# A change to a kernel

A Trainium2 kernel in raw Bass. Each change is traced through the code before it is run; then its result is given, and at the end why.

## The inputs

From the reference program:

~~~python
kernel_name = 'mk_seq_preln_d1_jaxref_r4_1eb070'
_drawn_inputs = setup_inputs
def setup_inputs(seed: int=0):
    np.random.seed(seed)
    _w = jnp.asarray
    def _L0_attn_setup():
        import jax, jax.numpy as jnp
        import numpy as np
        import math
        B, N, E, D = (4, 2048, 256, 64)
        key = jax.random.key(seed)
        kx, kq, kk, kv, ko = jax.random.split(key, 5)
        x = jax.random.normal(kx, (B, N, E), dtype=jnp.float32)
        wq = jnp.sign(jax.random.normal(kq, (D, E), dtype=jnp.float32)) / math.sqrt(E)
        wk = jnp.sign(jax.random.normal(kk, (D, E), dtype=jnp.float32)) / math.sqrt(E)
        wv = jnp.sign(jax.random.normal(kv, (D, E), dtype=jnp.float32)) / math.sqrt(E)
        wo = jnp.sign(jax.random.normal(ko, (E, D), dtype=jnp.float32)) / math.sqrt(D)
        return {'x': x, 'wq': wq, 'wk': wk, 'wv': wv, 'wo': wo}
    _L0_attn_in = _L0_attn_setup()
    def _L0_ffn_setup():
        import jax, jax.numpy as jnp
        import numpy as np
        from jax import lax
        H = 256
        E = 8
        E_MLP = E - 4
        TOP_K = 2
        I = 128
        KC = 4
        SHARED_SCALE = 1.0
        key = jax.random.key(seed)
        ks = jax.random.split(key, 8)
        B, S = (4, 1024)
        s_h = 1.0 / np.sqrt(H)
        s_i = 1.0 / np.sqrt(I)
        return {'hidden_states': jax.random.normal(ks[0], (B, S, H), dtype=jnp.float32), 'Wr': jax.random.normal(ks[1], (H, E), dtype=jnp.float32) * s_h, 'router_bias': jnp.zeros((E,), dtype=jnp.float32), 'Wg': jax.random.normal(ks[2], (E_MLP, H, I), dtype=jnp.float32) * s_h, 'Wu': jax.random.normal(ks[3], (E_MLP, H, I), dtype=jnp.float32) * s_h, 'Wd': jax.random.normal(ks[4], (E_MLP, I, H), dtype=jnp.float32) * s_i, 'conv_w': jax.random.normal(ks[5], (KC, 1, H), dtype=jnp.float32) * (1.0 / np.sqrt(KC)), 'conv_b': jnp.zeros((H,), dtype=jnp.float32)}
    _L0_ffn_in = _L0_ffn_setup()
    _d = {'L0_attn_x': _L0_attn_in['x'], 'L0_attn_wq': _L0_attn_in['wq'], 'L0_attn_wk': _L0_attn_in['wk'], 'L0_attn_wv': _L0_attn_in['wv'], 'L0_attn_wo': _L0_attn_in['wo'], 'L0_ffn_Wr': _L0_ffn_in['Wr'], 'L0_ffn_router_bias': _L0_ffn_in['router_bias'], 'L0_ffn_Wg': _L0_ffn_in['Wg'], 'L0_ffn_Wu': _L0_ffn_in['Wu'], 'L0_ffn_Wd': _L0_ffn_in['Wd'], 'L0_ffn_conv_w': _L0_ffn_in['conv_w'], 'L0_ffn_conv_b': _L0_ffn_in['conv_b']}
    _x0 = _d['L0_attn_x']
    _d['L0_attn_x'] = jax.random.normal(jax.random.fold_in(jax.random.key(seed), 1), (8, 2048, 256), dtype=_x0.dtype)
    del _x0
    return _d
def setup_inputs(seed=0):
    import zlib
    import numpy as np
    out = dict(_drawn_inputs(seed))
    spreads = {'L0_ffn_router_bias': (0.0, 0.8), 'L0_ffn_conv_b': (0.0, 0.8)}
    factors = {'L0_ffn_Wr': 8.0,
     'L0_ffn_Wg': 8.0,
     'L0_ffn_Wu': 8.0,
     'L0_ffn_Wd': 8.0,
     'L0_ffn_conv_w': 8.0}
    for name, (base, spread) in spreads.items():
        noise = np.random.default_rng([zlib.crc32(name.encode()), seed]).standard_normal(out[name].shape)
        drawn = base * np.exp(spread * noise) if base else spread * noise
        out[name] = jnp.asarray(drawn.astype(out[name].dtype))
    for name, factor in factors.items():
        out[name] = (out[name] * factor).astype(out[name].dtype)
    return out
~~~

## The kernel

This version passes the check below. Parts that the changes do not touch are left out, as marked.

~~~python
import math
from contextlib import ExitStack
import concourse.bass as bass
from concourse import mybir
F32 = mybir.dt.float32
F32R = mybir.dt.float32r
U32 = mybir.dt.uint32
ALU = mybir.AluOpType
ACT = mybir.ActivationFunctionType
AXX = mybir.AxisListType.X
P = 128
LAG = {"I": -1, "L": 0, "A": 1, "X": 4, "B": 5, "R": 6, "C": 7, "Y": 8}
UNROLL = 4
EPS_LN = 1e-5
EPS_W = 1e-9
class Step:
    def __init__(self, r, s, groups):
        self.r, self.s, self.groups = r, s, groups
    def on(self, stage):
        return 0 <= UNROLL * self.r + self.s - LAG[stage] < self.groups
    def was_on(self, stage):
        return 0 <= UNROLL * self.r + self.s - 1 - LAG[stage] < self.groups
    def later(self, stage, n):
        return UNROLL * self.r + self.s - LAG[stage] >= n
    def first(self, stage):
        return (self.s - LAG[stage]) % UNROLL == 0
    def last(self, stage):
        return (self.s - LAG[stage]) % UNROLL == UNROLL - 1
    def group(self, stage):
        return UNROLL * self.r + (self.s - LAG[stage])
    def slot(self, stage, n):
        return (self.s - LAG[stage]) % n
    def before(self, stage, per=1, extra=0):
        n = UNROLL * self.r + self.s - LAG[stage]
        return per * min(max(n, 0), self.groups) + extra
    def uses(self, stage, n, per=1, extra=0):
        k = (self.s - LAG[stage]) // n
        return self.r * (UNROLL // n * per) + (k * per + extra)
    def chains(self, per=1, extra=0):
        k = (self.s - LAG["B"] - 1) // UNROLL + 1
        return per * min(max(self.r + k, 0), self.groups // UNROLL) + extra
    def chain(self):
        return self.first("B") and self.on("B")
GU_BANK = [k % 3 for k in range(8)]
def program(nc, x, wq, wkT, wvT, woT, wr, rbias, wg, wu, wd, convwb, cw_rows, out):
    T, H = x.shape
    D = wq.shape[0]
    NE = wr.shape[1]
    EM, _, I = wg.shape
    KC = convwb.shape[1] - 1
    HC = H // P
    TG = 4
    GT = TG * P
    NG = T // GT
    SCALE = math.sqrt(3.0 / D)
    assert D == 64 and I == P and HC == 2 and NG % UNROLL == 0
    ROUNDS = (NG + max(LAG.values())) // UNROLL
    x_rows = x.rearrange("(n p) f -> p n f", p=P)
    out_rows = out.rearrange("(n p) f -> p n f", p=P)
    ctx = ExitStack()
    with ctx:
        def sb(name, shape, dt=F32):
            return ctx.enter_context(nc.sbuf_tensor(name, shape, dt))
        def bank(name):
            return ctx.enter_context(nc.psum_tensor(name, [P, 512], F32))
        def sem(name):
            return ctx.enter_context(nc.semaphore(name))
        wq_sb = sb("wq_sb", [D, H])
        wkT_sb = sb("wkT_sb", [P, HC, D])
        wvT_sb = sb("wvT_sb", [P, HC, D])
        woT_sb = sb("woT_sb", [D, H])
        wr_sb = sb("wr_sb", [P, HC, NE])
        wgu_hi = sb("wgu_hi", [P, 2, EM, HC, I], F32R)
        wgu_lo = sb("wgu_lo", [P, 2, EM, HC, I], F32R)
        wd_hi = sb("wd_hi", [P, EM, H], F32R)
        wd_lo = sb("wd_lo", [P, EM, H], F32R)
        conv_w = sb("conv_w", [P, HC, KC + 1])
        bias8 = sb("bias8", [P, NE])
        ident = sb("ident", [P, P])
        iota_u = sb("iota_u", [P, NE], U32)
        iota_f = sb("iota_f", [P, NE])
        eps_ln = sb("eps_ln", [P, TG])
        zero4 = sb("zero4", [P, TG])
        half_neg = sb("half_neg", [P, TG])
        inv_e = sb("inv_e", [P, TG * NE])
        xa = sb("xa", [P, 2, TG, H])
        stats1 = sb("stats1", [P, TG, 6])
# ... lines 88 to 91 left out
        xn = sb("xn", [P, 2, TG, H])
        xnT_hi = sb("xnT_hi", [P, 4, HC, GT], F32R)
        xnT_lo = sb("xnT_lo", [P, 4, HC, GT], F32R)
        gram = sb("gram", [P, 4, P])
        p1 = sb("p1", [P, HC, D])
        et = sb("et", [D, D])
        ff = sb("ff", [D, H])
        m_hi = sb("m_hi", [P, HC, H], F32R)
        m_lo = sb("m_lo", [P, HC, H], F32R)
        acc = sb("acc", [P, 4, TG, H])
        stats2 = sb("stats2", [P, TG, 6])
        mv2 = sb("mv2", [P, TG, 2])
        negm2 = sb("negm2", [P, TG])
        rstd2 = sb("rstd2", [P, TG])
        shift2 = sb("shift2", [P, TG])
        x2 = sb("x2", [P, 2, TG, H])
        PAD = KC - 1
        x2T = sb("x2T", [P, 2, HC, PAD + GT])
        x2T_hi = sb("x2T_hi", [P, 2, HC, GT], F32R)
        x2T_lo = sb("x2T_lo", [P, 2, HC, GT], F32R)
        logits = sb("logits", [P, TG * NE])
        enx = sb("enx", [P, TG * NE])
        den = sb("den", [P, TG * NE])
        score = sb("score", [P, TG, NE])
        biased = sb("biased", [P, TG, NE])
        top8 = sb("top8", [P, TG, 8])
        idx8 = sb("idx8", [P, TG, 8], U32)
        idxf = sb("idxf", [P, TG, 2])
        hot = sb("hot", [P, 2, TG, NE])
        chosen = sb("chosen", [P, TG, NE])
        raw = sb("raw", [P, TG, NE])
        wsum = sb("wsum", [P, TG])
        wsum_eps = sb("wsum_eps", [P, TG])
        winv = sb("winv", [P, TG])
        cw = sb("cw", [P, 2, NE, TG])
        coef = sb("coef", [P, 2, TG])
        cwT = sb("cwT", [EM * TG, P])
        cwb = sb("cwb", [P, 2, EM, GT])
        gate = sb("gate", [P, 2, GT])
        hid = sb("hid", [P, 2, GT])
        hid_hi = sb("hid_hi", [P, 2, GT], F32R)
        hid_lo = sb("hid_lo", [P, 2, GT], F32R)
# ... lines 134 to 139 left out
        ps_gram = bank("ps_gram")
        ps_gu = [bank(f"ps_gu{k}") for k in range(3)]
        ps_y = [bank(f"ps_y{h}") for h in range(2)]
        ps_sh = [bank(f"ps_sh{k}") for k in range(2)]
# ... lines 144 to 167 left out
        f_done, f_out = sem("f_done"), sem("f_out")
# ... lines 169 to 173 left out
        x1_ready = sem("x1_ready")
        stat2 = sem("stat2")
        aggr2 = sem("aggr2")
        veps2 = sem("veps2")
        rstd2_ready = sem("rstd2_ready")
        shift2_ready = sem("shift2_ready")
        x2_ready = sem("x2_ready")
        x2T_done = sem("x2T_done")
        x2T_ready = sem("x2T_ready")
        x2Thi_ready = sem("x2Thi_ready")
        x2Tlo_ready = sem("x2Tlo_ready")
        halo_ready = sem("halo_ready")
        router_done = sem("router_done")
        logits_ready = sem("logits_ready")
        enx_ready = sem("enx_ready")
        rt = sem("rt")
        cw_ready = sem("cw_ready")
        cwT_done = sem("cwT_done")
        cwT_ready = sem("cwT_ready")
        gu_done = sem("gu_done")
        gate_ready = sem("gate_ready")
        gatew_ready = sem("gatew_ready")
        hid_ready = sem("hid_ready")
        hidhi_ready = sem("hidhi_ready")
        hidlo_ready = [sem(f"hidlo_ready{k}") for k in range(2)]
        down_done = sem("down_done")
# ... lines 200 to 207 left out
        CT = HC * PAD
        N_LOADS = 7 + 2 * EM + 1
        NSPLIT = 3
        def steps(body):
            for r in range(ROUNDS):
                for s in range(UNROLL):
                    body(Step(r, s, NG))
        block = ctx.enter_context(nc.Block())
        @block.sync
        def _(sp):
            def load_x(st):
                if st.later("I", 2):
                    sp.wait_ge(xn_ready, st.before("I", TG, -TG))
                sp.dma_start(xa[:, st.slot("I", 2)], x_rows[:, bass.ds(st.group("I") * TG, TG), :])\
                    .then_inc(xa_loaded[st.slot("I", 2)], 16)
# ... lines 223 to 227 left out
            sp.dma_start(woT_sb[:, :], woT).then_inc(w_loaded, 16)
            sp.dma_start(wr_sb[:, :, :], wr.rearrange("(c p) e -> p c e", p=P)).then_inc(w_loaded, 16)
            sp.dma_start(conv_w[:, :, :], convwb.rearrange("(c p) k -> p c k", p=P)).then_inc(w_loaded, 16)
            sp.dma_start(bias8[:, :], rbias.partition_broadcast(P)).then_inc(w_loaded, 16)
# ... lines 232 to 267 left out
        def _(pe):
            def three(dst, a_hi, a_lo, b_hi, b_lo, start, stop):
                nc.tensor.matmul(dst, a_hi, b_hi, start=start, stop=False, skip_group_check=True)
                nc.tensor.matmul(dst, a_hi, b_lo, start=False, stop=False, skip_group_check=True)
                return nc.tensor.matmul(dst, a_lo, b_hi, start=False, stop=stop, skip_group_check=True)
            def gate_up(st, k):
                e, w = divmod(k, 2)
                q = st.slot("C", 2)
                if k == 0:
                    pe.wait_ge(x2Tlo_ready, st.before("C", HC, HC))
                if k >= 3:
                    ke, kw = divmod(k - 3, 2)
                    pe.wait_ge((gate_ready, hid_ready)[kw], st.before("C", EM, ke + 1))
                else:
                    ke, kw = divmod((6, 7, 5)[k], 2)
                    if st.later("C", 1):
                        pe.wait_ge((gate_ready, hid_ready)[kw], st.before("C", EM, ke + 1 - EM))
                for c in range(HC):
                    last = three(ps_gu[GU_BANK[k]][:, :], wgu_hi[:, w, e, c], wgu_lo[:, w, e, c],
                                 x2T_hi[:, q, c], x2T_lo[:, q, c], c == 0, c == HC - 1)
                last.then_inc(gu_done, 1)
            def down(st, stage, e):
                pe.wait_ge(hidlo_ready[e % 2], st.before(stage, EM // 2, e // 2 + 1))
                q = e % 2
                for h in range(2):
                    for k in range(2):
                        tok = slice((2 * h + k) * P, (2 * h + k + 1) * P)
                        last = three(ps_y[h][:, k * H:(k + 1) * H], hid_hi[:, q, tok], hid_lo[:, q, tok],
                                     wd_hi[:, e], wd_lo[:, e], False, e == EM - 1)
                    if h == 0 and e == EM - 1:
                        last.then_inc(y_done, 1)
                last.then_inc(down_done, 1)
            def conv_transpose(st):
                pe.wait_ge(conv_ready, st.before("C", CT, CT))
                if st.later("C", 1):
                    pe.wait_ge(out_ready, st.before("C", 2))
                for h in range(2):
                    for k in range(2):
                        t = 2 * h + k
                        for c in range(HC):
                            at = k * H + c * P
                            last = nc.tensor.matmul(ps_y[h][:, at:at + P], conv[:, c, t * P:(t + 1) * P],
                                                    ident[:, :], is_transpose=True, start=(at == 0), stop=False,
                                                    skip_group_check=True)
                last.then_inc(conv_moved, 1)
            def gram_matrix(st):
                pe.wait_ge(xn_ready, st.before("A", TG, TG))
# ... lines 315 to 317 left out
                for t in range(TG):
# ... lines 319 to 322 left out
                    last = nc.tensor.matmul(ps_gram[:, H:H + P], xn[:, q, t, P:H], xn[:, q, t, P:H],
                                            start=False, stop=stop, skip_group_check=True)
                last.then_inc(gram_done, 1)
            def xn_transpose(st, c):
                pe.wait_ge(xn_ready, st.before("A", TG, TG))
                if c == 1 and st.on("R"):
                    pe.wait_ge(cwT_ready, st.before("R", 1, 1))
                elif st.on("B"):
                    pe.wait_ge(x1_ready, st.before("B", 2, 2 - c))
                elif st.later("A", 1):
                    pe.wait_ge(xnTlo_ready, st.before("A", HC, c - 1))
                for t in range(TG):
                    last = nc.tensor.transpose(ps_sh[c][:, t * P:(t + 1) * P],
                                               xn[:, st.slot("A", 2), t, c * P:(c + 1) * P], ident[:, :])
                last.then_inc(xnT_done, 1)
            def x2_transpose(st, c):
                if st.was_on("A"):
                    pe.wait_ge(xnTlo_ready, st.before("A", HC, c - 1))
                elif c == 0:
                    pe.wait_ge(x1_ready, st.before("B", 2))
                else:
                    pe.wait_ge(cwT_ready, st.before("R"))
                for t in range(TG):
                    if c == 0:
                        pe.wait_ge(x2_ready, st.before("R", TG, t + 1))
                    last = nc.tensor.transpose(ps_sh[c][:, t * P:(t + 1) * P],
                                               x2[:, st.slot("R", 2), t, c * P:(c + 1) * P], ident[:, :])
                last.then_inc(x2T_done, 1)
            def router(st):
                pe.wait_ge(x2T_ready, st.before("R", HC, HC))
                pe.wait_ge(x2Tlo_ready, st.before("R", HC, 1))
                b, q = ps_sh[0], st.slot("R", 2)
                for t in range(TG):
                    for c in range(HC):
                        last = nc.tensor.matmul(b[:, t * NE:(t + 1) * NE],
                                                x2T[:, q, c, PAD + t * P:PAD + (t + 1) * P], wr_sb[:, c],
                                                start=(c == 0), stop=(c == HC - 1))
                last.then_inc(router_done, 1)
            def attention(st, h):
                if h == 0 and st.chain():
                    pe.wait_ge(mlo_out, st.chains(1, 1))
                if h == 0 and st.on("R"):
                    pe.wait_ge(x2Tlo_ready, st.before("R", HC, HC))
                elif h == 0:
                    pe.wait_ge(xnTlo_ready, st.before("A", HC))
                elif st.on("R"):
                    pe.wait_ge(logits_ready, st.before("R", 1, 1))
                else:
                    pe.wait_ge(xnTlo_ready, st.before("A", HC, -1))
                if h == 0:
                    pe.wait_ge(xnTlo_ready, st.before("B", HC, HC))
                b, q = ps_sh[1 - h], st.slot("B", 4)
                for k in range(2):
                    tok = slice((2 * h + k) * P, (2 * h + k + 1) * P)
                    for c in range(HC):
                        last = three(b[:, k * H:(k + 1) * H], xnT_hi[:, q, c, tok], xnT_lo[:, q, c, tok],
                                     m_hi[:, c], m_lo[:, c], c == 0, c == HC - 1)
                last.then_inc(attn_done, 1)
            def weights_transpose(st):
                pe.wait_ge(cw_ready, st.before("R", 1, 1))
                if st.on("B"):
                    pe.wait_ge(x1_ready, st.before("B", 2, 1))
                else:
                    pe.wait_ge(x2Tlo_ready, st.before("R", HC, HC))
                nc.tensor.transpose(ps_sh[1][0:EM * TG, 0:P],
                                    cw[:, st.slot("R", 2), 0:EM].rearrange("p e t -> p (e t)"), ident[:, :])\
                    .then_inc(cwT_done, 1)
            def chain_gramT(st):
                pe.wait_ge(gram_out, st.chains(1, 1))
                nc.tensor.transpose(ps_gram[:, 0:P], gram[:, 1], ident[:, :]).then_inc(gramT_done, 1)
            def chain_p1(st):
                pe.wait_ge(gramT_out, st.chains(1, 1))
                for m, blocks in enumerate((((0, 0), (3, 1)), ((1, 0), (2, 1)))):
                    for n, (b, c) in enumerate(blocks):
                        last = nc.tensor.matmul(ps_gram[:, m * D:(m + 1) * D], gram[:, b], wvT_sb[:, c],
                                                start=(n == 0), stop=(n == len(blocks) - 1))
                last.then_inc(p1_done, 1)
            def chain_et(st):
                pe.wait_ge(p1_out, st.chains(1, 1))
                for c in range(HC):
                    last = nc.tensor.matmul(ps_gram[0:D, 0:D], p1[:, c], wkT_sb[:, c], start=(c == 0),
                                            stop=(c == HC - 1))
                last.then_inc(et_done, 1)
            def chain_f(st):
                nc.tensor.matmul(ps_gram[0:D, 0:H], et[:, :], woT_sb[:, :], start=True, stop=True).then_inc(f_done, 1)
            def chain_m(st):
                pe.wait_ge(f_out, st.chains(1, 1))
                for c in range(HC):
                    last = nc.tensor.matmul(ps_gram[:, c * H:(c + 1) * H], wq_sb[:, c * P:(c + 1) * P], ff[:, :],
                                            start=True, stop=True)
                last.then_inc(m_done, 1)
            pe.wait_ge(ident_ready, 1)
            def body(st):
# ... lines 416 to 428 left out
                if m_on:
                    chain_gramT(st)
                if r_on:
                    x2_transpose(st, 1)
                if m_on:
                    chain_p1(st)
                if c_on:
                    gate_up(st, 2)
                if m_on:
                    chain_et(st)
                if r_on:
                    router(st)
                if m_on:
                    pe.wait_ge(et_out, st.chains(1, 1))
                if c_on:
                    gate_up(st, 3)
                if m_on:
                    chain_f(st)
                if c_on:
                    gate_up(st, 4)
                if m_on:
                    chain_m(st)
                if c_on:
                    conv_transpose(st)
                    down(st, "C", 0)
                if b_on and not m_on:
                    attention(st, 0)
                if c_on:
                    gate_up(st, 5)
# ... lines 458 to 480 left out
        def _(act):
            def copy(dst, src, scale=1.0):
                return nc.scalar.activation(dst, src, ACT.Copy, scale=scale)
            def silu(st, e):
                act.wait_ge(gu_done, st.before("C", 2 * EM, 2 * e + 1))
                if st.later("C", 1) or e > 1:
                    act.wait_ge(hid_ready, st.before("C", EM, e - 1))
                nc.scalar.activation(gate[:, e % 2], ps_gu[GU_BANK[2 * e]][:, :], ACT.Silu)\
                    .then_inc(gate_ready, 1)
            def hid_high(st, e):
                act.wait_ge(hid_ready, st.before("C", EM, e + 1))
                if st.later("C", 1) or e > 1:
                    act.wait_ge(down_done, st.before("C", EM, e - 1))
                copy(hid_hi[:, e % 2], hid[:, e % 2]).then_inc(hidhi_ready, 1)
            def x2T_out(st, c):
                act.wait_ge(x2T_done, st.before("R", HC, c + 1))
                q = st.slot("R", 2)
                if c == 0:
                    if st.later("R", 1):
                        act.wait_ge(halo_ready, st.before("R"))
                    if st.later("R", 2):
                        act.wait_ge(conv_ready, st.before("R", CT, -CT))
                        act.wait_ge(gu_done, st.before("R", 2 * EM, -2 * EM))
                copy(x2T[:, q, c, PAD:PAD + GT], ps_sh[c][:, :]).then_inc(x2T_ready, 1)
                copy(x2T_hi[:, q, c], ps_sh[c][:, :]).then_inc(x2Thi_ready, 1)
            def chain_copy(st, done, count, pairs, out_sem, scale=1.0):
                act.wait_ge(done, count)
                for dst, src in pairs:
                    copy(dst, src, scale).then_inc(out_sem, 1)
            def split_weights():
                act.wait_ge(w_loaded, 16 * N_LOADS)
                copy(wgu_hi[:, 0].rearrange("p e c i -> p (e c i)"), wg_st.rearrange("p e c i -> p (e c i)"))\
                    .then_inc(whi_ready, 1)
                copy(wgu_hi[:, 1].rearrange("p e c i -> p (e c i)"), wu_st.rearrange("p e c i -> p (e c i)"))\
                    .then_inc(whi_ready, 1)
                copy(wd_hi[:, :, :], wd_st).then_inc(whi_ready, 1)
            def xnT_high(st, c):
                act.wait_ge(xnT_done, st.before("A", HC, c + 1))
                copy(xnT_hi[:, st.slot("A", 4), c], ps_sh[c][:, :]).then_inc(xnThi_ready, 1)
            def norm1(st):
                q = st.slot("L", 2)
                act.wait_ge(shift1_ready, st.before("L", 1, 1))
                if st.later("L", 2):
                    act.wait_ge(gram_done, st.before("L", 1, -1))
                    act.wait_ge(xnT_done, st.before("L", HC, -HC))
                for t in range(TG):
                    nc.scalar.activation(xn[:, q, t], xa[:, q, t], ACT.Identity, bias=shift1[:, t:t + 1],
                                         scale=rstd1[:, t:t + 1]).then_inc(xn_ready, 1)
            def norm2(st):
                q = st.slot("B", 2)
                act.wait_ge(shift2_ready, st.before("B", 1, 1))
                if st.later("B", 2):
                    act.wait_ge(relu_added, st.before("B", 1, -1))
                    act.wait_ge(x2T_done, st.before("B", HC, -HC))
                for t in range(TG):
                    nc.scalar.activation(x2[:, q, t], acc[:, st.slot("B", 4), t], ACT.Identity,
                                         bias=shift2[:, t:t + 1], scale=rstd2[:, t:t + 1]).then_inc(x2_ready, 1)
            def body(st):
# ... lines 539 to 544 left out
                if c_on:
                    silu(st, 0)
                if r_on:
                    x2T_out(st, 0)
                if m_on:
                    chain_copy(st, gramT_done, st.chains(1, 1),
                               [(gram[:, 3], ps_gram[:, 0:P])], gramT_out)
                if r_on:
                    x2T_out(st, 1)
                if m_on:
                    chain_copy(st, p1_done, st.chains(1, 1),
                               [(p1[:, :, :], ps_gram[:, 0:HC * D].rearrange("p (c d) -> p c d", c=HC))], p1_out)
                if c_on:
                    silu(st, 1)
                if m_on:
                    chain_copy(st, et_done, st.chains(1, 1), [(et[:, :], ps_gram[0:D, 0:D])], et_out)
                if r_on:
                    act.wait_ge(router_done, st.before("R", 1, 1))
                    if st.later("R", 1):
                        act.wait_ge(enx_ready, st.before("R"))
                    copy(logits[:, :], ps_sh[0][:, 0:TG * NE]).then_inc(logits_ready, 1)
                if m_on:
                    chain_copy(st, f_done, st.chains(1, 1), [(ff[:, :], ps_gram[0:D, 0:H])], f_out, SCALE)
                if c_on:
                    hid_high(st, 0)
                if m_on:
                    chain_copy(st, m_done, st.chains(1, 1),
                               [(m_hi[:, :, :], ps_gram[:, :].rearrange("p (c n) -> p c n", c=HC))], mhi_out)
                if c_on:
                    silu(st, 2)
                    q = st.slot("C", 2)
                    for t in range(TG):
                        act.wait_ge(ident_added, st.before("C", TG, t + 1))
                        nc.scalar.activation(x2[:, q, t], x2[:, q, t], ACT.Relu, scale=cw[:, q, EM + 3, t:t + 1])\
                            .then_inc(relu_ready, 1)
                    hid_high(st, 1)
                if r_on:
                    q = st.slot("R", 2)
                    act.wait_ge(x2T_ready, st.before("R", HC, HC))
                    if st.later("R", 1):
                        act.wait_ge(conv_moved, st.before("R"))
                    for c in range(HC):
                        nc.scalar.activation(conv[:, c], x2T[:, q, c, PAD:PAD + GT], ACT.Identity,
                                             bias=conv_w[:, c, KC:KC + 1], scale=conv_w[:, c, PAD:PAD + 1])\
                            .then_inc(tap_ready, 1)
# ... lines 590 to 594 left out
                if r_on:
                    act.wait_ge(cwT_done, st.before("R", 1, 1))
                    if st.later("R", 1):
                        act.wait_ge(cw_stored, st.before("R", 16))
                    copy(cwT[:, :], ps_sh[1][0:EM * TG, 0:P]).then_inc(cwT_ready, 1)
                if st.on("A") and r_on:
                    xnT_high(st, 0)
# ... lines 602 to 609 left out
        def _(dve):
            v = nc.vector
            def turn(sem, count):
                dve.wait_ge(sem, count)
                v.tensor_copy(tick[:, :], iota_f[0:1, 0:1])
            def hidden(st, e):
                dve.wait_ge(gatew_ready, st.before("C", EM, e + 1))
                dve.wait_ge(gu_done, st.before("C", 2 * EM, 2 * e + 2))
                if st.later("C", 1) or e > 1:
                    dve.wait_ge(hidlo_ready[e % 2], st.before("C", EM // 2, e // 2))
                v.tensor_tensor(hid[:, e % 2], ps_gu[GU_BANK[2 * e + 1]][:, :], gate[:, e % 2], ALU.mult)\
                    .then_inc(hid_ready, 1)
            def hid_low(st, e):
                dve.wait_ge(hidhi_ready, st.before("C", EM, e + 1))
                v.tensor_tensor(hid_lo[:, 0], hid[:, 0], hid_hi[:, 0].bitcast(F32), ALU.subtract)\
                    .then_inc(hidlo_ready[0], 1)
            def conv_tap(st, n):
                q, k = st.slot("C", 2), PAD - 1 - n
                for c in range(HC):
                    if n == 0:
                        dve.wait_ge(tap_ready, st.before("C", HC, c + 1))
                    else:
                        dve.wait_ge(conv_ready, st.before("C", CT, HC * (n - 1) + c + 1))
                    v.scalar_tensor_tensor(conv[:, c], x2T[:, q, c, k:k + GT], conv_w[:, c, k:k + 1],
                                           conv[:, c], ALU.mult, ALU.add).then_inc(conv_ready, 1)
            def norm1_stats(st):
                q = st.slot("L", 2)
                dve.wait_ge(xa_loaded[q], st.uses("L", 2, 16, 16))
                if st.later("L", 1):
                    dve.wait_ge(shift1_ready, st.before("L"))
                for t in range(TG):
                    v.bn_stats(stats1[:, t], xa[:, q, t]).then_inc(stat1, 1)
                turn(stat1, st.before("L", TG, TG))
                for t in range(TG):
                    v.bn_aggr(mv1[:, t], stats1[:, t]).then_inc(aggr1, 1)
            def residual(st, h):
                q = st.slot("B", 4)
                dve.wait_ge(attn_done, st.before("B", 2, h + 1))
                if h == 0:
                    dve.wait_ge(acc_loaded[q], st.uses("B", 4, 16, 16))
                two = acc[:, q, 2 * h:2 * h + 2].rearrange("p t n -> p (t n)")
                v.tensor_tensor(two, ps_sh[1 - h][:, :], two, ALU.add).then_inc(x1_ready, 1)
            def norm2_stats(st):
                dve.wait_ge(x1_ready, st.before("B", 2, 2))
                if st.later("B", 1):
                    dve.wait_ge(shift2_ready, st.before("B"))
                for t in range(TG):
                    v.bn_stats(stats2[:, t], acc[:, st.slot("B", 4), t]).then_inc(stat2, 1)
                turn(stat2, st.before("B", TG, TG))
                for t in range(TG):
                    v.bn_aggr(mv2[:, t], stats2[:, t]).then_inc(aggr2, 1)
            RT = 12 + 2 * TG
            def flat(t):
                return t.rearrange("p t e -> p (t e)")
            def route(st):
                q = st.slot("R", 2)
                issued = [0]
                def after():
                    dve.wait_ge(rt, st.before("R", RT, issued[0]))
                def done(ins):
                    issued[0] += 1
                    ins.then_inc(rt, 1)
                dve.wait_ge(enx_ready, st.before("R", 1, 1))
                done(v.tensor_scalar(den[:, :], enx[:, :], 1.0, None, ALU.add))
                after()
# ... lines 675 to 700 left out
                after()
                if st.later("R", 2):
                    dve.wait_ge(relu_ready, st.before("R", TG, -TG))
                    dve.wait_ge(cwT_done, st.before("R", 1, -1))
                v.tensor_tensor(cw[:, q].rearrange("p e t -> p t e"), raw[:, :, :],
                                winv[:, :].unsqueeze(2).broadcast_to([P, TG, NE]), ALU.mult).then_inc(cw_ready, 1)
                dve.wait_ge(cw_ready, st.before("R", 1, 1))
                done(v.tensor_tensor(coef[:, q], cw[:, q, EM], cw[:, q, EM + 2], ALU.add))
                assert issued[0] == RT
            def x2T_low(st, c):
                q = st.slot("R", 2)
                dve.wait_ge(x2Thi_ready, st.before("R", HC, c + 1))
                v.tensor_tensor(x2T_lo[:, q, c], ps_sh[c][:, :], x2T_hi[:, q, c].bitcast(F32), ALU.subtract)\
                    .then_inc(x2Tlo_ready, 1)
            def split_weights():
                dve.wait_ge(w_loaded, 16 * N_LOADS)
                dve.wait_ge(whi_ready, NSPLIT)
                for hi, lo, full in ((wgu_hi[:, 0].rearrange("p e c i -> p (e c i)"),
                                      wgu_lo[:, 0].rearrange("p e c i -> p (e c i)"),
                                      wg_st.rearrange("p e c i -> p (e c i)")),
                                     (wgu_hi[:, 1].rearrange("p e c i -> p (e c i)"),
                                      wgu_lo[:, 1].rearrange("p e c i -> p (e c i)"),
                                      wu_st.rearrange("p e c i -> p (e c i)")),
                                     (wd_hi[:, :, :], wd_lo[:, :, :], wd_st)):
                    v.tensor_tensor(lo, full, hi.bitcast(F32), ALU.subtract).then_inc(wlo_ready, 1)
            def output(st, h):
                k = st.slot("Y", 4)
                if h == 0:
                    dve.wait_ge(y_done, st.before("Y", 1, 1))
                else:
                    dve.wait_ge(down_done, st.before("Y", EM, EM))
                dve.wait_ge(relu_added, st.before("Y", 1, 1))
                two = acc[:, k, 2 * h:2 * h + 2].rearrange("p t n -> p (t n)")
                v.tensor_tensor(two, ps_y[h][:, :], two, ALU.add).then_inc(out_ready, 1)
            def body(st):
                c_on, y_on, r_on, b_on, m_on = st.on("C"), st.on("Y"), st.on("R"), st.on("B"), st.chain()
                if st.group("L") == LAG["B"]:
                    split_weights()
                if r_on:
                    q = st.slot("R", 2)
                    if st.later("R", 1):
                        dve.wait_ge(x2T_ready, st.before("R", HC))
                    if st.later("R", 2):
                        dve.wait_ge(conv_ready, st.before("R", CT, -CT))
                    if st.first("R"):
                        v.memset(x2T[:, q, :, 0:PAD], 0.0).then_inc(halo_ready, 1)
                    else:
                        v.tensor_copy(x2T[:, q, :, 0:PAD], x2T[:, 1 - q, :, GT:GT + PAD]).then_inc(halo_ready, 1)
                if c_on:
                    dve.wait_ge(halo_ready, st.before("C", 1, 1))
                    conv_tap(st, 0)
                if st.on("L"):
                    norm1_stats(st)
                if r_on:
                    x2T_low(st, 0)
                if c_on:
                    conv_tap(st, 1)
                if r_on:
                    x2T_low(st, 1)
                if y_on:
                    output(st, 0)
                    output(st, 1)
                if c_on:
                    hidden(st, 0)
                    conv_tap(st, 2)
                    hid_low(st, 0)
                    hidden(st, 1)
                    q = st.slot("C", 2)
                    dve.wait_ge(rt, st.before("C", RT, RT))
                    for t in range(TG):
                        a = acc[:, st.slot("C", 4), t]
                        v.scalar_tensor_tensor(a, x2[:, q, t], coef[:, q, t:t + 1], a, ALU.mult, ALU.add)\
                            .then_inc(ident_added, 1)
                if m_on:
                    dve.wait_ge(mhi_out, st.chains(1, 1))
                    v.tensor_tensor(m_lo[:, :, :], ps_gram[:, :].rearrange("p (c n) -> p c n", c=HC),
                                    m_hi[:, :, :].bitcast(F32), ALU.subtract).then_inc(mlo_out, 1)
                if c_on:
                    dve.wait_ge(relu_ready, st.before("C", TG, TG))
                    k = st.slot("C", 4)
                    v.tensor_tensor(acc[:, k], acc[:, k], x2[:, st.slot("C", 2)], ALU.add).then_inc(relu_added, 1)
                    hidden(st, 2)
                if r_on and c_on:
# ... lines 784 to 794 left out
                if st.on("A"):
                    for c in range(HC):
                        q = st.slot("A", 4)
                        if not r_on:
                            dve.wait_ge(xnT_done, st.before("A", HC, c + 1))
                            v.tensor_copy(xnT_hi[:, q, c], ps_sh[c][:, :]).then_inc(xnThi_ready, 1)
                        dve.wait_ge(xnThi_ready, st.before("A", HC, c + 1))
                        v.tensor_tensor(xnT_lo[:, q, c], ps_sh[c][:, :], xnT_hi[:, q, c].bitcast(F32), ALU.subtract)\
                            .then_inc(xnTlo_ready, 1)
            dve.wait_ge(iota_ready, 1)
            v.tensor_copy(iota_f[:, :], iota_u[:, :]).then_inc(iotaf_ready, 1)
            dve.wait_ge(iotaf_ready, 1)
            steps(body)
        @block.gpsimd
        def _(pool):
            g = nc.gpsimd
            g.memset(ident[:, :], 0.0).then_inc(zeroed, 1)
            pool.wait_ge(zeroed, 1)
            g.affine_select(out=ident[:, :], in_=ident[:, :], compare_op=ALU.not_equal, fill=1.0, base=0,
                            pattern=[[-1, P]], channel_multiplier=1).then_inc(ident_ready, 1)
            g.iota(iota_u[:, :], pattern=[[1, NE]], base=0, channel_multiplier=0).then_inc(iota_ready, 1)
            g.memset(half_neg[:, :], -0.5).then_inc(const_ready, 1)
            g.memset(inv_e[:, :], math.exp(-1.0)).then_inc(const_ready, 1)
            g.memset(eps_ln[:, :], EPS_LN).then_inc(const_ready, 1)
            g.memset(zero4[:, :], 0.0).then_inc(const_ready, 1)
            pool.wait_ge(const_ready, 4)
            def norm_factors(mv, negm, rstd, shift, aggr, aggr_n, veps, veps_n, rstd_ready, rstd_n, ready):
                pool.wait_ge(aggr, aggr_n)
                g.tensor_tensor(mv[:, :, 1], mv[:, :, 1], eps_ln[:, :], ALU.add).then_inc(veps, 1)
                g.tensor_tensor(negm[:, :], zero4[:, :], mv[:, :, 0], ALU.subtract).then_inc(veps, 1)
                pool.wait_ge(veps, veps_n)
                g.tensor_tensor(rstd[:, :], mv[:, :, 1], half_neg[:, :], ALU.pow).then_inc(rstd_ready, 1)
                pool.wait_ge(rstd_ready, rstd_n)
                g.tensor_tensor(shift[:, :], negm[:, :], rstd[:, :], ALU.mult).then_inc(ready, 1)
            def norm1_factors(st):
                if st.on("L"):
                    if st.later("L", 1):
                        pool.wait_ge(xn_ready, st.before("L", TG))
                    norm_factors(mv1, negm1, rstd1, shift1, aggr1, st.before("L", TG, TG), veps1,
                                 st.before("L", 2, 2), rstd1_ready, st.before("L", 1, 1), shift1_ready)
            def gate_weight(st, e):
                q = st.slot("C", 2)
                if e == 0:
                    pool.wait_ge(cwb_loaded[q], st.uses("C", 2, 16, 16))
                pool.wait_ge(gate_ready, st.before("C", EM, e + 1))
                g.tensor_tensor(gate[:, e % 2], gate[:, e % 2], cwb[:, q, e], ALU.mult).then_inc(gatew_ready, 1)
            def hid_low(st, e):
                pool.wait_ge(hidhi_ready, st.before("C", EM, e + 1))
                g.tensor_tensor(hid_lo[:, 1], hid[:, 1], hid_hi[:, 1].bitcast(F32), ALU.subtract)\
                    .then_inc(hidlo_ready[1], 1)
            def body(st):
                c_on, r_on = st.on("C"), st.on("R")
                if not c_on:
                    norm1_factors(st)
                if c_on:
                    gate_weight(st, 0)
                    gate_weight(st, 1)
                if r_on:
                    pool.wait_ge(logits_ready, st.before("R", 1, 1))
                    g.tensor_tensor(enx[:, :], inv_e[:, :], logits[:, :], ALU.pow).then_inc(enx_ready, 1)
                if c_on:
                    gate_weight(st, 2)
                    hid_low(st, 1)
                    norm1_factors(st)
                    gate_weight(st, 3)
                if st.on("B"):
                    if st.later("B", 1):
                        pool.wait_ge(x2_ready, st.before("B", TG))
                    norm_factors(mv2, negm2, rstd2, shift2, aggr2, st.before("B", TG, TG), veps2,
                                 st.before("B", 2, 2), rstd2_ready, st.before("B", 1, 1), shift2_ready)
                if c_on:
                    hid_low(st, 3)
            steps(body)
def kernel(**inputs):
    import numpy as np
    import concourse.bacc as bacc
    from concourse.bass_utils import run_bass_kernel_spmd as run
    nc = bacc.Bacc("TRN2", target_bir_lowering=False, num_devices=1)
    a = {k.split("_", 1)[1]: np.asarray(v) for k, v in inputs.items()}
    B, N, H = a["attn_x"].shape
    KC = a["ffn_conv_w"].shape[0]
    EM = a["ffn_Wg"].shape[0]
# ... lines 877 to 890 left out
    for name, v in laid_out.items():
        v = np.ascontiguousarray(v)
        arrays[f"in_{name}"] = v
        args.append(nc.dram_tensor(f"in_{name}", v.shape, mybir.dt.from_np(v.dtype), kind="ExternalInput").ap())
    group = 4 * P
    args.append(nc.dram_tensor("cw_rows", (B * N // group, EM, group), F32, kind="Internal").ap())
    args.append(nc.dram_tensor("out_0", (B * N, H), F32, kind="ExternalOutput").ap())
# ... lines 898 to 901 left out
~~~

## The check

Each version is built for the chip and then run in the instruction-level simulator with its race detector on. The run must end, and the outputs must be finite and agree with the reference within bounds. A version can fail by a data race, a semaphore race, a deadlock, NaN or inf, wrong values, a read of memory that it has not written, or a refusal by the build. The simulator fills memory that was never written with NaN and refuses most reads of bytes that still belong to an earlier tile.

## Change 1, to the kernel above

~~~diff
--- before.py
+++ after.py
@@ -70,6 +70,7 @@
         wvT_sb = sb("wvT_sb", [P, HC, D])
         woT_sb = sb("woT_sb", [D, H])
         wr_sb = sb("wr_sb", [P, HC, NE])
+        wr2 = sb("wr2", [P, HC, P], F32R)
         wgu_hi = sb("wgu_hi", [P, 2, EM, HC, I], F32R)
         wgu_lo = sb("wgu_lo", [P, 2, EM, HC, I], F32R)
         wd_hi = sb("wd_hi", [P, EM, H], F32R)
@@ -109,7 +110,9 @@
         x2T = sb("x2T", [P, 2, HC, PAD + GT])
         x2T_hi = sb("x2T_hi", [P, 2, HC, GT], F32R)
         x2T_lo = sb("x2T_lo", [P, 2, HC, GT], F32R)
-        logits = sb("logits", [P, TG * NE])
+        logitsT = sb("logitsT", [P, GT])
+        parts = sb("parts", [P, TG, 2 * NE])
+        logits = sb("logits", [P, TG, NE])
         enx = sb("enx", [P, TG * NE])
         den = sb("den", [P, TG * NE])
         score = sb("score", [P, TG, NE])
@@ -183,7 +186,11 @@
         x2Thi_ready = sem("x2Thi_ready")
         x2Tlo_ready = sem("x2Tlo_ready")
         halo_ready = sem("halo_ready")
+        wr_zeroed, wrhi_out, wrlo_out = sem("wr_zeroed"), sem("wrhi_out"), sem("wrlo_out")
         router_done = sem("router_done")
+        logitsT_ready = sem("logitsT_ready")
+        parts_done = sem("parts_done")
+        parts_ready = sem("parts_ready")
         logits_ready = sem("logits_ready")
         enx_ready = sem("enx_ready")
         rt = sem("rt")
@@ -349,15 +356,24 @@
                                                x2[:, st.slot("R", 2), t, c * P:(c + 1) * P], ident[:, :])
                 last.then_inc(x2T_done, 1)
             def router(st):
-                pe.wait_ge(x2T_ready, st.before("R", HC, HC))
-                pe.wait_ge(x2Tlo_ready, st.before("R", HC, 1))
+                if st.before("R") == 0:
+                    pe.wait_ge(wrlo_out, 1)
                 b, q = ps_sh[0], st.slot("R", 2)
-                for t in range(TG):
+                for half, x2T_half in enumerate((x2T_hi, x2T_lo)):
+                    if half == 0:
+                        pe.wait_ge(x2Tlo_ready, st.before("R", HC, 1))
+                    else:
+                        pe.wait_ge(x2Tlo_ready, st.before("R", HC, HC))
                     for c in range(HC):
-                        last = nc.tensor.matmul(b[:, t * NE:(t + 1) * NE],
-                                                x2T[:, q, c, PAD + t * P:PAD + (t + 1) * P], wr_sb[:, c],
-                                                start=(c == 0), stop=(c == HC - 1))
+                        last = nc.tensor.matmul(b[:, :], wr2[:, c], x2T_half[:, q, c], start=(half == 0 and c == 0),
+                                                stop=(half == 1 and c == HC - 1), skip_group_check=True)
                 last.then_inc(router_done, 1)
+            def logits_transpose(st):
+                pe.wait_ge(logitsT_ready, st.before("R", 1, 1))
+                for t in range(TG):
+                    last = nc.tensor.transpose(ps_sh[0][:, t * P:(t + 1) * P], logitsT[:, t * P:(t + 1) * P],
+                                               ident[:, :])
+                last.then_inc(parts_done, 1)
             def attention(st, h):
                 if h == 0 and st.chain():
                     pe.wait_ge(mlo_out, st.chains(1, 1))
@@ -366,7 +382,7 @@
                 elif h == 0:
                     pe.wait_ge(xnTlo_ready, st.before("A", HC))
                 elif st.on("R"):
-                    pe.wait_ge(logits_ready, st.before("R", 1, 1))
+                    pe.wait_ge(parts_ready, st.before("R", 1, 1))
                 else:
                     pe.wait_ge(xnTlo_ready, st.before("A", HC, -1))
                 if h == 0:
@@ -442,6 +458,8 @@
                     pe.wait_ge(et_out, st.chains(1, 1))
                 if c_on:
                     gate_up(st, 3)
+                if r_on:
+                    logits_transpose(st)
                 if m_on:
                     chain_f(st)
                 if c_on:
@@ -509,6 +527,8 @@
                     copy(dst, src, scale).then_inc(out_sem, 1)
             def split_weights():
                 act.wait_ge(w_loaded, 16 * N_LOADS)
+                act.wait_ge(wr_zeroed, 1)
+                copy(wr2[:, :, 0:NE], wr_sb[:, :, :]).then_inc(wrhi_out, 1)
                 copy(wgu_hi[:, 0].rearrange("p e c i -> p (e c i)"), wg_st.rearrange("p e c i -> p (e c i)"))\
                     .then_inc(whi_ready, 1)
                 copy(wgu_hi[:, 1].rearrange("p e c i -> p (e c i)"), wu_st.rearrange("p e c i -> p (e c i)"))\
@@ -560,11 +580,15 @@
                     chain_copy(st, et_done, st.chains(1, 1), [(et[:, :], ps_gram[0:D, 0:D])], et_out)
                 if r_on:
                     act.wait_ge(router_done, st.before("R", 1, 1))
+                    copy(logitsT[:, :], ps_sh[0][:, :]).then_inc(logitsT_ready, 1)
+                if m_on:
+                    chain_copy(st, f_done, st.chains(1, 1), [(ff[:, :], ps_gram[0:D, 0:H])], f_out, SCALE)
+                if r_on:
+                    act.wait_ge(parts_done, st.before("R", 1, 1))
                     if st.later("R", 1):
-                        act.wait_ge(enx_ready, st.before("R"))
-                    copy(logits[:, :], ps_sh[0][:, 0:TG * NE]).then_inc(logits_ready, 1)
-                if m_on:
-                    chain_copy(st, f_done, st.chains(1, 1), [(ff[:, :], ps_gram[0:D, 0:H])], f_out, SCALE)
+                        act.wait_ge(logits_ready, st.before("R"))
+                    copy(parts[:, :, :], ps_sh[0][:, :].rearrange("p (t n) -> p t n", t=TG)[:, :, 0:2 * NE])\
+                        .then_inc(parts_ready, 1)
                 if c_on:
                     hid_high(st, 0)
                 if m_on:
@@ -714,6 +738,9 @@
                     .then_inc(x2Tlo_ready, 1)
             def split_weights():
                 dve.wait_ge(w_loaded, 16 * N_LOADS)
+                dve.wait_ge(wrhi_out, 1)
+                v.tensor_tensor(wr2[:, :, NE:2 * NE], wr_sb[:, :, :], wr2[:, :, 0:NE].bitcast(F32), ALU.subtract)\
+                    .then_inc(wrlo_out, 1)
                 dve.wait_ge(whi_ready, NSPLIT)
                 for hi, lo, full in ((wgu_hi[:, 0].rearrange("p e c i -> p (e c i)"),
                                       wgu_lo[:, 0].rearrange("p e c i -> p (e c i)"),
@@ -753,10 +780,9 @@
                     norm1_stats(st)
                 if r_on:
                     x2T_low(st, 0)
+                    x2T_low(st, 1)
                 if c_on:
                     conv_tap(st, 1)
-                if r_on:
-                    x2T_low(st, 1)
                 if y_on:
                     output(st, 0)
                     output(st, 1)
@@ -813,6 +839,7 @@
             g.affine_select(out=ident[:, :], in_=ident[:, :], compare_op=ALU.not_equal, fill=1.0, base=0,
                             pattern=[[-1, P]], channel_multiplier=1).then_inc(ident_ready, 1)
             g.iota(iota_u[:, :], pattern=[[1, NE]], base=0, channel_multiplier=0).then_inc(iota_ready, 1)
+            g.memset(wr2[:, :, :], 0.0).then_inc(wr_zeroed, 1)
             g.memset(half_neg[:, :], -0.5).then_inc(const_ready, 1)
             g.memset(inv_e[:, :], math.exp(-1.0)).then_inc(const_ready, 1)
             g.memset(eps_ln[:, :], EPS_LN).then_inc(const_ready, 1)
@@ -850,8 +877,14 @@
                     gate_weight(st, 0)
                     gate_weight(st, 1)
                 if r_on:
+                    pool.wait_ge(parts_ready, st.before("R", 1, 1))
+                    if st.later("R", 1):
+                        pool.wait_ge(enx_ready, st.before("R"))
+                    g.tensor_tensor(logits[:, :, :], parts[:, :, 0:NE], parts[:, :, NE:2 * NE], ALU.add)\
+                        .then_inc(logits_ready, 1)
                     pool.wait_ge(logits_ready, st.before("R", 1, 1))
-                    g.tensor_tensor(enx[:, :], inv_e[:, :], logits[:, :], ALU.pow).then_inc(enx_ready, 1)
+                    g.tensor_tensor(enx[:, :], inv_e[:, :], logits[:, :, :].rearrange("p t e -> p (t e)"), ALU.pow)\
+                        .then_inc(enx_ready, 1)
                 if c_on:
                     gate_weight(st, 2)
                     hid_low(st, 1)
~~~

### Trace

1. Hunks in order.
 - New `wr2` [128, 2, 128] F32R, 1 KiB a partition.
 - `logits` becomes [P, TG, NE]; new `logitsT` [P, 512] (2 KiB) and `parts` [P, 4, 16] (256 B).
 - Semaphores `wr_zeroed`, `wrhi_out`, `wrlo_out`, `logitsT_ready`, `parts_done`, `parts_ready`.
 - `router`: drops the `x2T_ready` wait and the fp32 product; multiplies `wr2[:, c]` with `x2T_hi`, then `x2T_lo`, into all of `ps_sh[0]`. New `logits_transpose` on `ps_sh[0]`.
 - `attention` with h = 1 waits on `parts_ready`.
 - PE body: `logits_transpose` after `gate_up(st, 3)`.
 - ACT: the hi copy into `wr2`; copies of `logitsT` and `parts` around the f copy.
 - DVE: the lo half of `wr2`; `x2T_low(st, 1)` moves ahead of `conv_tap(st, 1)`.
 - Pool: memset of `wr2`; the add into `logits`; `pow` on the reshaped view.

2. Space and shapes. Growth is about 3.3 KiB a partition; some allocations are left out, so no total can be formed. `wr2[:, c]` is a 128 by 128 stationary operand and `x2T_half[:, q, c]` a 128 by 512 moving one, so the output is 128 by 512 fp32, exactly one 2 KiB bank. Columns 0:8 of `wr2` are hi, 8:16 lo and the rest zero, so output rows 0:16 carry the two partial logits. The Pool add has both operands in SBUF (`parts`), so GpSimd does not touch PSUM. A Pool memset of an F32R view is new here; the Trainium skill does not say that it is refused, and Pool already writes F32R in its `hid_low`.

3. Who fills `wr2` before the first read? Pool memset increments `wr_zeroed`; ACT runs `act.wait_ge(wr_zeroed, 1)`, copies hi, increments `wrhi_out`; DVE waits `wrhi_out` and writes lo with `wrlo_out`. The DVE call comes at `st.group("L") == LAG["B"]`, step 5. The PE waits `wrlo_out` at `st.before("R") == 0`, which for the first router is step 6. That chain orders memset, hi, lo and read.

4. Accumulation flags. The start flag is set at half 0, c 0 only, and clears the bank's written bits on all four quadrants; the other three matmuls add to the same 512 columns, and stop falls at half 1, c 1. The sum is hi·x_hi + hi·x_lo plus the lo rows' products, complete after the add of `parts`. Arithmetic holds.

5. Router reads on the first trip: step 6, r = 1, s = 2, R group 0, slot q = 0, HC = 2. For half 0 the PE runs `pe.wait_ge(x2Tlo_ready, st.before("R", HC, 1))`, that is `x2Tlo_ready` >= 1. It then runs the inner loop `for c in range(HC)` with `x2T_half = x2T_hi`: it reads `x2T_hi[:, 0, 0]` and next `x2T_hi[:, 0, 1]`. The wait for `x2Tlo_ready` >= 2 comes only at half 1.

6. Does count 1 cover chunk 1 of `x2T_hi`? The first increment is from `x2T_low(st, 0)` on DVE, which waits `x2Thi_ready` >= 1, the increment of ACT's `x2T_out(st, 0)`. Chunk 1 is written by `copy(x2T_hi[:, q, c], ps_sh[c][:, :]).then_inc(x2Thi_ready, 1)` in `x2T_out(st, 1)`, which raises `x2Thi_ready` to 2. Only `x2T_low(st, 1)` waits for 2, and its own increment is the second of `x2Tlo_ready`. So the wait at half 0 proves nothing about chunk 1.

7. Might another PE wait between the transpose and the router cover it? At step 6 m_on is false, since `first("B")` needs s = 1, so `chain_p1` and `chain_et` are absent. `c_on` is false (lag 7), so `gate_up(st, 2)` is absent too. Printed PE order is `x2_transpose(st, 1)` then `router(st)`. The transpose's own waits look back at earlier consumers of `ps_sh[1]`, and the ACT copy has to come after this very transpose. The removed line `pe.wait_ge(x2T_ready, st.before("R", HC, HC))` used to require ACT to have reached the x2T copy of chunk 1; it would not itself have covered the later hi copy. Nothing closes the gap.

8. A middle trip: step 10 (s = 2), R group 4, C group 3. `gate_up(st, 2)` waits `hid_ready` for C group 2's expert 2, a previous-step event. Router half 0 waits `x2Tlo_ready` >= 9, while chunk 1's hi copy gives `x2Thi_ready` = 10. Same gap. On s = 1 steps `chain_et` waits `p1_out`, whose ACT copy is issued after `x2T_out(st, 1)`; given ScalarE's strict FIFO that covers those steps only. On the last R trip, m_on is false again and the gap stands.

9. How likely is an actual overlap? After `x2Thi_ready` 1, DVE needs one PSUM subtraction over 512 columns, roughly 0.66 us, then the PE one 512-column matmul before chunk 1. ACT needs two copies of 512 columns, roughly 1.1 us. The PE can reach chunk 1 during or before the copy. At slot 0 on step 6 the bytes have never been written, so the failure could also be a read of never-written bytes if DVE is not late from `norm1_stats`. Whatever the timing, the write and the read remain unordered.

10. Deadlock check. ACT's order is logitsT copy, f copy, then `parts_done`; PE's is `logits_transpose`, `chain_f`. On s = 1, ACT waits `f_done` after `logitsT_ready` has been given, so the PE can transpose and reach `chain_f`. `gate_up(st, 3)` needs only `gate_ready` from `silu(st, 0)`, earlier on ACT. Pool's two `gate_weight` calls need `silu(st, 1)`, ahead of ACT's `router_done` wait. DVE's earlier `x2T_low(st, 1)` needs `x2T_out(st, 1)`, which waits on nothing that `conv_tap(st, 1)` gives. No cycle is visible.

11. Reuse. `logitsT` is rewritten after ACT saw the previous `parts_done`; `parts` after `act.wait_ge(logits_ready, st.before("R"))`; `logits` after Pool's own `enx_ready` wait. `ps_sh[0]` passes router, logitsT copy, transpose after `logitsT_ready`, parts copy, then `attention` h = 1 after `parts_ready`. `x2T_hi` and `x2T_lo` are overwritten two groups later behind `gu_done` of group n-2, issued on the PE after that group's router; matmuls complete in order. These hold. Parts of the PE and ACT `body` and `route` are left out and are not judged.

12. Weighing. The fault is the half-0 read of `x2T_hi[:, q, 1]` under `x2Tlo_ready` count 1: an unordered ACT write and PE read, present on every schedule from step 6. A read of never-written bytes is possible with the same access but depends on timing. The forecast is a data race.

Verdict before the run: it fails with a data race (chance of passing: 5 in 100).

### Result

The version was refused by the build.

~~~text
AssertionError: memset: ap has dtype dt.float32r, which MEMSET cannot write (the compiler back end fails NEFF generation with NCC_IXCG864, an ISA check); memset a float32 bitcast of the access pattern instead, ap.bitcast(dt.float32), which fills it with the constant's float32 bits (a float32r matmul truncates the low 12 mantissa bits of whatever the tile holds)
  line 931, in kernel: program(nc, *args)
  line 834, in program: @block.gpsimd
  line 842, in _: g.memset(wr2[:, :, :], 0.0).then_inc(wr_zeroed, 1)
~~~

## Trying a fix

The message refuses `g.memset(wr2[:, :, :], 0.0)`, which the change adds, because MEMSET cannot write float32r. The change declares `wr2` with `F32R`, while the other printed memsets write `F32` tiles. Step 2 let this line through by analogy with Pool's `hid_low`, but that is a `tensor_tensor`. The zeros need a float32 view of the same bytes; `wr2` itself must stay F32R for the matmuls, and its copy and subtraction keep their rounding form.

The refusal hid the ordering fault of steps 5 to 8. `router` reads both chunks of `x2T_hi` at half 0, while `x2Tlo_ready` at `HC, 1` covers only chunk 0. Waiting there for `x2Thi_ready` at `HC, HC` covers chunk 1, and the early `x2Tlo_ready` wait still protects `ps_sh[0]`.

~~~diff
--- before.py
+++ after.py
@@ -362,4 +362,5 @@
                 for half, x2T_half in enumerate((x2T_hi, x2T_lo)):
                     if half == 0:
+                        pe.wait_ge(x2Thi_ready, st.before("R", HC, HC))
                         pe.wait_ge(x2Tlo_ready, st.before("R", HC, 1))
                     else:
@@ -840,5 +841,5 @@
                             pattern=[[-1, P]], channel_multiplier=1).then_inc(ident_ready, 1)
             g.iota(iota_u[:, :], pattern=[[1, NE]], base=0, channel_multiplier=0).then_inc(iota_ready, 1)
-            g.memset(wr2[:, :, :], 0.0).then_inc(wr_zeroed, 1)
+            g.memset(wr2[:, :, :].bitcast(F32), 0.0).then_inc(wr_zeroed, 1)
             g.memset(half_neg[:, :], -0.5).then_inc(const_ready, 1)
             g.memset(inv_e[:, :], math.exp(-1.0)).then_inc(const_ready, 1)
~~~

The float32 view has the same bytes, and zero has the same bits in it, so the refusal should go. ACT reaches both `x2Thi_ready` increments without needing `router`, so the new wait adds no cycle. The next group's increment needs a later `x2T_done`, so it is ordered after the wait. The left-out parts of the bodies, the space total and the router's split precision remain risks, but the printed order and arithmetic favour a pass. Chance of passing: 84 in 100.

The patched version passed the check.

The pass confirms that the build accepts the float32 view and that the printed orders end with right values; it was not run on a chip. No run tested the `x2Thi_ready` wait alone. The view cures the refusal. The wait orders slightly more than needed: it also holds back chunk 0's product until ACT's hi copy of chunk 1 is done. Placed before the half 0 product with c = 1, it would hold back only the product that reads chunk 1 and what follows it.

## Why change 1 failed

The deciding rule is that MEMSET has its own dtype check, which float32r does not pass. It comes from the message. The builder raises it while it records the Pool block, so no semaphore or ordering question is reached.

Before the change, every F32R tensor in the printed code was filled by copies and subtractions, which the builder accepts, and no printed memset touched one.

The first hunk of the patch, the `x2Thi_ready` wait, answers a separate rule: a count proves only what its increments are ordered after. The failing version's race was not run.

On a chip. The build refuses this version, so no program exists and nothing reaches a chip.

The trace in hindsight. Step 2 went wrong. It met the deciding access and closed it with "Pool already writes F32R in its `hid_low`". The printed code offered a hint, not the rule: every printed memset target was float32. Whoever knows that MEMSET cannot write float32r could settle it from the two `wr2` lines.

Steps 5 to 8 found a second fault, which the code supports, but the build stopped first and the run did not show it. The patched version does not have it. Step 12 ranked this race first, though a build refusal comes before any race.

To carry over. When a change memsets a float32r tensor, check that MEMSET itself may write that dtype; another instruction on the same engine writing float32r does not show it, and the message names a float32 bitcast as the accepted form.
